# GNN aggregation layer followed by a routed mixture-of-experts feed-forward block

A Trainium2 kernel in raw Bass, and a series of changes to it. Each change is traced through the code, then its result is given.

The kernel normalizes rows of 128 tokens, multiplies them by the GNN weights, aggregates over the adjacency matrix, and then runs a shared feed-forward block and routed experts. Each engine has its own instruction stream, and counting semaphores order the streams. In the first loop over `t`, the tensor engine transposes a normalized tile into `bank[4 + t % 2]`, and the scalar and vector engines split it into `xnT_hi` and `xnT_lo`, each with two slots. `z_tile(t)` multiplies these into `bank[6 + t % 2]`, from which `z_high`, `z_low` and, for the first four tiles, `z_and_bias` read. Banks and slots are reused two tiles later, guarded by the counts `xnT_ps`, `xnT_hi_ok`, `xnT_lo_ok`, `z_ps`, `z_ok`, `bias_added` and `z_copied`.

## The inputs

The reference program's inputs, by name, type and shape:

~~~text
x: float32 [2048, 256]
adj: float32 [2048, 2048]
L0_gnn_W: float32 [256, 256]
L0_gnn_b: float32 [256]
L0_ffn_gate_w: float32 [8, 256]
L0_ffn_w1: float32 [8, 1024, 256]
L0_ffn_w2: float32 [8, 256, 1024]
L0_ffn_w3: float32 [8, 1024, 256]
L0_ffn_sw1: float32 [1024, 256]
L0_ffn_sw2: float32 [256, 1024]
~~~

## The kernel

This version passes the check below. Parts that the changes do not touch are left out, as marked.

~~~python
from contextlib import ExitStack
import concourse.bass as bass
from concourse import mybir
F32 = mybir.dt.float32
F32R = mybir.dt.float32r
BF16 = mybir.dt.bfloat16
I32 = mybir.dt.int32
U32 = mybir.dt.uint32
ALU = mybir.AluOpType
ACT = mybir.ActivationFunctionType
AX_X = mybir.AxisListType.X
P = 128
BANK = 512
EPS = 1e-5
def gnn_moe(nc, x_in, adj_t, w_in, b_in, gate_t, experts, sw1_t, sw2_t, out):
    N, D = out.shape
    E = gate_t.shape[1]
    I = sw1_t.shape[1]
    NT = N // P
    KD = D // P
    NI = I // P
    QT = BANK // P
    NQ = NT // QT
    CJ = 2
    NC = NT // CJ
    RAW = 4
    TURN = NT - 4
    AR = 4
    HALF = 2 * P
    NB = 2 * NQ * NI
    STEPS = NT + E - 1
    WCOL = experts.shape[2]
    W2AT = 2 * KD * I
    EC = 12
    ECW = WCOL // EC
    ER = 4
    EP = [0, W2AT // 4, W2AT, WCOL]
    EUP = W2AT // ECW
    IH = I // BANK
    assert KD == 2 and IH == 2 and NT == NQ * QT and RAW % 2 == 0 and NC % RAW == 0
    ROW = D + 2
    REGION = N + P
    SPARE = E * REGION
    sorted_x = nc.dram_tensor("sorted_x", (SPARE + P, ROW), F32, kind="Internal").ap()
    XR = 4
# ... lines 46 to 48 left out
    def place(name, shape, dtype, at=None):
        n = size[dtype]
        for k in shape[1:]:
            n *= k
        n = (n + 31) // 32 * 32
        where = top if at is None else at
        t = nc.alloc_sbuf_tensor_at(name, shape, dtype, offset=where[0])
        where[0] += n
        assert where[0] <= nc.sbuf_usable_end, (name, where[0])
        return t
    resid = place("resid", [P, NT, D], F32)
    y_at = [top[0]]
    rows = place("rows", [P, NT, ROW], F32)
    norm = rows[:, :, 0:D]
    xfT_hi = place("xfT_hi", [P, 2, KD, BANK], F32R)
    xfT_lo = place("xfT_lo", [P, 2, KD, BANK], F32R)
    y_rows = place("y_rows", [P, STEPS, D], F32, y_at)
    assert y_at[0] <= top[0]
    gel = place("gel", [P, 2, HALF], F32)
    gel_hi = place("gel_hi", [P, 2, HALF], F32R)
    gel_lo = place("gel_lo", [P, 2, HALF], F32R)
    xs = place("xs", [P, XR, ROW], F32)
    pad_row = place("pad_row", [P, ROW], F32)
    xsT_hi = place("xsT_hi", [P, KD, P], F32R)
    xsT_lo = place("xsT_lo", [P, KD, P], F32R)
    ident = place("ident", [P, P], F32)
    ident_r = place("ident_r", [P, P], F32R)
    ones = place("ones", [P, P], BF16)
    before = place("before", [P, P], BF16)
    gate_r = place("gate_r", [P, KD, 2 * E], F32R)
    gate_out = place("gate_out", [P, BANK], F32)
    gate_raw = place("gate_raw", [P, KD, E], F32)
    e_less = place("e_less", [P, NT, E], F32)
    k128 = place("k128", [P, E, NT], F32)
    s_iota = place("s_iota", [P, STEPS, E], F32)
    upto = place("upto", [P, E, E], F32)
    eps = place("eps", [P, 1], F32)
    stats = place("stats", [P, QT, 6], F32)
    mv = place("mv", [P, QT, 2], F32)
    rstd = place("rstd", [P, QT], F32)
    std = place("std", [P, QT], F32)
    shift = place("shift", [P, QT], F32)
    deg = place("deg", [P, QT], F32)
    dinv2 = place("dinv2", [P, QT], F32)
    logit = place("logit", [P, NT, E], F32)
    top1 = place("top1", [P, QT], F32)
    choice = place("choice", [P, QT], F32)
    hot = place("hot", [P, QT, E], F32)
    hot_b = place("hot_b", [P, NT, E], BF16)
    r_a = place("r_a", [P, QT, E], F32)
    rank_base = place("rank_base", [P, E], F32)
    first_row = place("first_row", [P, E], F32)
    counts = place("counts", [P, E], F32)
    gap = place("gap", [P, E], F32)
    weight = place("weight", [P, 3, QT], F32)
    tiles = place("tiles", [P, E], F32)
    ends = place("ends", [P, E], F32)
    r_e = place("r_e", [P, E, NT], F32)
    r_s = place("r_s", [P, STEPS, E], F32)
    pos_f = place("pos_f", [P, QT], F32)
    fill_row = place("fill_row", [P, E], I32)
    step_row = place("step_row", [P, STEPS], I32)
    step_at = place("step_at", [P, STEPS], F32)
    pos = place("pos", [P, NT], U32)
    step_f = place("step_f", [P, STEPS], F32)
    step_chunks = place("step_chunks", [P, STEPS], I32)
    step_i = place("step_i", [P, STEPS], I32)
    step_slot = place("step_slot", [P, STEPS], I32)
    end_i = place("end_i", [P, E], I32)
    table_use = place("table_use", [P, 1], F32)
    row_token = place("row_token", [P, STEPS], U32)
# ... lines 120 to 148 left out
    LAST = (NQ - 2) * 2 * NI
    EARLY_RANKS_AT, STD_AT, THIRD_RANKS_AT, XF_AT, GATE_AT, RANKS_AT = 9, 8, 9, 10, 13, 16
    LATE_TANH_AT = 16
    DVE_AT = 26
    EARLY, MORE = 4, 8
    FIRST_ROWS = 3
    STORE_FROM = 3 * EC + ER
    with ExitStack() as ctx:
        bank = [ctx.enter_context(nc.psum_tensor(f"bank{i}", [P, BANK], F32)) for i in range(8)]
        def acc(q, it):
            return bank[(4 if q % 2 else 0) + it]
        def other(q):
            return 0 if q % 2 else 4
        def xf_bank(q, b):
            return bank[other(q + 1) + b]
        def gate_bank(q):
            return bank[4 if q == NQ - 1 else other(q + 1) + 2]
        def logit_in(q):
            return bank[(4, 0, 7, 5)[q]][:, 0:QT * 2 * E]
        def rank_in(q, first, n):
            at = QT * 2 * E + first
            return bank[(4, 0, 7, 5)[q]][:, at:at + n]
        def degree_in(q):
            return bank[other(q) + (3 if q > 0 else 1)][:, 0:QT]
        def up_bank(m):
            stage = min(m // (2 * NI), NQ - 2)
            return bank[(4 if m >= (2 * NQ - 1) * NI else other(stage + 1)) + m % 2]
        def shared_bank(hq, k):
            if hq % 2:
                return acc(min(hq // 2 + 1, NQ - 1), 2 + k)
            return bank[other(min(hq // 2, NQ - 2) + 1) + 2 + k]
        def sem(name):
            return ctx.enter_context(nc.semaphore(name))
# ... lines 182 to 260 left out
        def two_tiles(xfT, q, b):
            return xfT[:, q % 2, :, b * HALF:(b + 1) * HALF].rearrange("p k (t n) -> p t k n", t=2)
        def raw_at(e, c):
            slot = c % ER if isinstance(e, int) and e < 2 else c
            return slot, eraw[:, slot, :] if slot < ER else eraw_more[:, slot - ER, :]
        def raws_loaded(e, c):
            if isinstance(e, int) and e < 2:
                return (e * (EC // ER) + (c // ER + 1)) * 16
            return e * 16 + ((2 * (EC // ER) - 1) * 16 if c < ER else -16)
        def shared_piece(i, sw1, sw2):
            if i < 4:
                return sw1[:, i // 2, (i % 2) * BANK:(i % 2 + 1) * BANK]
            return sw2[:, 2 * (i - 4):2 * (i - 3)]
        def piece_bank(i):
            at = bank[(2, 3, 0, 1, 2, 3, 2, 3)[i]][:, :]
            return at if i < 4 else at.rearrange("p (a n) -> p a n", a=2)
        def xsT_in(s):
            if isinstance(s, int) and s == 0:
                return bank[1][:, 0:D]
            if isinstance(s, int) and s == 1:
                return bank[5][:, HALF:HALF + D]
            return bank[7][:, 0:D]
        block = ctx.enter_context(nc.Block())
        @block.sync
        def _(sp):
            def rows_of_x(first, last, loaded):
                sp.dma_start(resid[:, first:last, :], x_in[:, first:last, :]).then_inc(loaded, 16)
            def chunk(q, c, n):
                if n is not None:
                    sp.wait_ge(adj_lo_ok, (n - RAW + 1) * CJ)
                    sp.wait_ge(adj_counted, (n - RAW + 1) * CJ)
                src = adj_t[c * CJ * P:(c + 1) * CJ * P, bass.ds(q * BANK, BANK)]
                sp.dma_start(araw[:, c % RAW, :, :], src.rearrange("(j p) i -> p j i", p=P)
                             ).then_inc(adj_loaded[c % RAW], 16)
            rows_of_x(0, 1, x_first)
            rows_of_x(1, QT, x_loaded[0])
            rows_of_x(QT, 2 * QT, x_loaded[1])
            for c in range(NC):
                chunk(0, c, c if c >= RAW else None)
                if 1 <= c < NQ - 1:
                    rows_of_x((c + 1) * QT, (c + 2) * QT, x_loaded[c + 1])
            with sp.Fori(1, NQ) as q:
                for c in range(NC):
                    chunk(q, c, q * NC + c)
            def rows_of_out(first, last):
                sp.dma_start(out[first * P:last * P, :].rearrange("(t p) d -> p t d", p=P), resid[:, first:last, :]
                             ).then_inc(x2_stored, 16)
            sp.wait_ge(sh_free, NT // 2)
            rows_of_out(0, NT // 2)
            for e in range(E):
                for c in range(EC):
                    n = e * EC + c
                    if n == MORE:
                        sp.wait_ge(counted, 1)
                        for a in range(E):
                            row = sp.value_load(fill_row[0:1, a:a + 1], min_val=0, max_val=SPARE - P)
                            sp.dma_start(sorted_x[bass.ds(row, P), :], pad_row[:]).then_inc(filled, 16)
                    slot, to = raw_at(e, c)
                    if e == 2 and c == ER:
                        sp.wait_ge(sh_used, NB)
                    if e > 2:
                        sp.wait_ge(elo_ok, n - EC + 1)
                    elif n >= ER and slot < ER:
                        sp.wait_ge(elo_ok, n - ER + 1)
                    sp.dma_start(to, experts[e, :, c * ECW:(c + 1) * ECW]).then_inc(eraw_loaded[slot], 16)
                    if n == EC + 1:
                        sp.wait_ge(routed, 1)
                        sp.wait_ge(scattered, 16 * NT)
                        sp.wait_ge(filled, 16 * (E + 1))
                    if EC + 1 <= n < EC + 1 + FIRST_ROWS:
                        for i in range(n - EC - 1, n - EC):
                            row = sp.value_load(step_row[0:1, i:i + 1], min_val=0, max_val=SPARE)
                            sp.dma_start(xs[:, i, :], sorted_x[bass.ds(row, P), :]).then_inc(xs_loaded[i], 16)
                    if n == STORE_FROM:
                        sp.wait_ge(sh_free, 2 * 2 * NQ)
                    if STORE_FROM <= n < STORE_FROM + 3 * NT and (n - STORE_FROM) % 6 == 0:
                        t = NT // 2 + (n - STORE_FROM) // 6
                        rows_of_out(t, t + 1)
            sp.wait_ge(out_stored, 16 * STEPS)
        @block.gpsimd
        def _(pool):
            selfs = [0]
            def then_wait(ins):
                selfs[0] += 1
                ins.then_inc(pool_self, 1)
                pool.wait_ge(pool_self, selfs[0])
            then_wait(pool.memset(ident[:], 0.0))
            pool.affine_select(out=ident[:], in_=ident[:], compare_op=ALU.not_equal, fill=1.0, base=0,
                               pattern=[[-1, P]], channel_multiplier=1).then_inc(consts, 1)
            then_wait(pool.memset(pad_row[:], 0.0))
            pool.memset(pad_row[:, D:D + 1], float(2 * NT * P)).then_inc(consts, 1)
            pool.iota(rows[:, :, D:D + 1], pattern=[[P, NT], [0, 1]], base=0, channel_multiplier=1,
                      allow_small_or_imprecise_dtypes=True).then_inc(consts, 1)
            then_wait(pool.memset(ones[:], 1.0))
            pool.affine_select(out=before[:], in_=ones[:], compare_op=ALU.is_gt, fill=0.0, base=0,
                               pattern=[[1, P]], channel_multiplier=-1).then_inc(consts, 1)
            then_wait(pool.memset(upto[:], 1.0))
            pool.affine_select(out=upto[:], in_=upto[:], compare_op=ALU.is_ge, fill=0.0, base=0,
                               pattern=[[1, E], [-1, E]], channel_multiplier=0).then_inc(consts, 1)
# ... lines 360 to 370 left out
            def adj_lows(q, first, last):
                for j in range(first, last):
                    adj_low(j % (RAW * CJ), q * NT + j)
            def adj_low(u, n):
                pool.wait_ge(adj_hi_ok, n + 1)
                pool.tensor_tensor(a_lo[:, u % AR, :], araw[:, u // CJ, u % CJ, :],
                                   a_hi[:, u % AR, :].bitcast(F32), ALU.subtract).then_inc(adj_lo_ok, 1)
            def first_lows():
                for t in range(NT):
                    adj_low(t % (RAW * CJ), t)
            def shared_lows(first, n):
                if n == 0:
                    return
                def one(u, m):
                    pool.wait_ge(sh_hi, m + 1)
                    pool.tensor_tensor(gel_lo[:, u, :], gel[:, u, :], gel_hi[:, u, :].bitcast(F32),
                                       ALU.subtract).then_inc(sh_lo, 1)
                if n == 2:
                    for u in range(2):
                        one(u, first + u)
                else:
                    with pool.Fori(0, n // 2) as m:
                        for u in range(2):
                            one(u, m * 2 + (first + u))
            def expert_high(e, slot, h, loaded=ehi_loaded):
                src = experts[bass.ds(e, 1), :, :].rearrange("a p n -> (a p) n")
                pool.dma_start(ering[:, slot, 0, EP[h]:EP[h + 1]], src[:, EP[h]:EP[h + 1]]
                               ).then_inc(loaded[h], 16)
            def end_of(e):
                return pool.value_load(end_i[0:1, bass.ds(e, 1)], min_val=1, max_val=STEPS + 1)
            def low(e, slot, c, first=False):
                if c * ECW in EP:
                    h = EP.index(c * ECW)
                    if first:
                        pool.wait_ge(ehi_first[h], 16)
                    else:
                        pool.wait_ge(ehi_loaded[h], e * 16)
                raw_slot, raw = raw_at(e, c)
# ... lines 409 to 412 left out
            def expert(e, slot, last=None, ahead=None, next_at=EC - 3):
                for c in range(EC):
                    static = isinstance(e, int)
                    if c == EC // 4 and last is not None:
                        pool.wait_ge(steps_done, last)
                        if static:
                            low(e, slot, c)
                        expert_high(e, slot, 2)
                        if static:
                            continue
                    if c == next_at and ahead is not None:
                        pool.wait_ge(xsT_ps, ahead)
                        if static:
# ... lines 426 to 452 left out
                expert_high(0, 0, h, ehi_first)
                shared_lows(LAST + 2 + 2 * h, 2)
            shared_lows(LAST + 8, 2)
            pool.wait_ge(ln_ready, 2 * NT)
            for h in range(3):
                expert_high(1, 1, h)
            for i in range(QT):
                scatter(2, i, i + 1)
                shared_lows(LAST + 10 + 2 * i, 2)
            for i in range(QT):
                scatter(3, i, i + 1)
                shared_lows(LAST + 18 + 2 * i, 2)
            pool.wait_ge(elo_ok, MORE)
            for c in range(MORE, EC):
                low(0, 0, c, True)
            pool.wait_ge(routed, 1)
            expert(1, 1, ahead=end_of(0), next_at=EC - 1)
            with pool.Fori(1, E // 2 - 1) as pair:
                for u in range(2):
                    expert(pair * 2 + u, u, end_of(pair * 2 + (u - 2)), ahead=end_of(pair * 2 + (u - 1)))
            expert(E - 2, 0, end_of(E - 4), ahead=end_of(E - 3))
            expert(E - 1, 1, end_of(E - 3))
            pool.wait_ge(x2_stored, 16 * (1 + NT // 2))
            for s in range(STEPS):
                pool.wait_ge(token_ok, s + 1)
                pool.wait_ge(y_ok, s + 1)
                pool.indirect_dma_start(out=out, out_offset=bass.IndirectOffsetOnAxis(ap=row_token[:, s:s + 1], axis=0),
                                        in_=y_rows[:, s, :], in_offset=None, bounds_check=NT * P - 1,
                                        oob_is_err=False, compute_op=ALU.add).then_inc(out_stored, 16)
        @block.scalar
        def _(act):
            act.dma_start(w_raw[:], w_in.rearrange("(k p) n -> p k n", p=P)).then_inc(w_loaded, 16)
            def load_table(function):
                act.activation(table_use[:], eps[:], function)
            def stds(k, first=0, last=QT):
                act.wait_ge(var_ready, QT * k + last)
                act.activation(std[:, first:last], mv[:, first:last, 1], ACT.Sqrt, bias=eps[:, 0:1]
                               ).then_inc(std_ready, 1)
            def scaled_rows(t, k):
                act.wait_ge(scale_ready, k)
                act.activation(norm[:, t, :], resid[:, t, :], ACT.Identity, bias=shift[:, t % QT:t % QT + 1],
                               scale=rstd[:, t % QT:t % QT + 1]).then_inc(ln_ready, 1)
            def xn_high(t):
                act.wait_ge(xnT_ps, t + 1)
                if t >= 2:
                    act.wait_ge(z_ps, t - 1)
                act.activation(xnT_hi[:, t % 2], bank[4 + t % 2][:, 0:D].rearrange("p (k n) -> p k n", k=KD),
                               ACT.Copy).then_inc(xnT_hi_ok, 1)
            def z_high(t):
                act.wait_ge(z_ps, t + 1)
                act.activation(zz[:, t, 0, :], bank[6 + t % 2][:, 0:D], ACT.Copy).then_inc(z_hi_ok, 1)
                if t >= QT:
                    act.activation(norm[:, t, :], bank[6 + t % 2][:, 0:D], ACT.Copy).then_inc(z_copied, 1)
            def adj_high(u, loads, used):
                act.wait_ge(adj_loaded[u // CJ], loads * 16)
                if used is not None:
                    act.wait_ge(agg_tile, used)
                act.activation(a_hi[:, u % AR, :], araw[:, u // CJ, u % CJ, :], ACT.Copy).then_inc(adj_hi_ok, 1)
            act.wait_ge(dve_consts, 1)
            load_table(ACT.Sqrt)
            stds(0, 0, 1)
            act.wait_ge(w_loaded, 16)
            act.activation(w_hi[:], w_raw[:], ACT.Copy).then_inc(split_hi, 1)
            act.dma_start(bias[:], b_in.rearrange("(a d) -> a d", a=1).partition_broadcast(P)
                          ).then_inc(bias_loaded, 16)
            xn_high(0)
            stds(0, 1, QT)
            act.wait_ge(consts, 1)
            act.activation(ident_r[:], ident[:], ACT.Copy).then_inc(split_hi, 1)
            xn_high(1)
            LATER = (6, 9)
            for t in range(NT):
                z_high(t)
                if t != 2 and t + 2 < NT:
                    xn_high(4 if t == 3 else t + 2)
                if t % QT == 1 and 1 < t // QT + 1 < NQ:
                    stds(t // QT + 1)
                adj_high(t % (RAW * CJ), t // (RAW * CJ) + 1, t - AR + 1 if t >= AR else None)
                if t == 1:
                    stds(1)
                if t == 3:
                    xn_high(5)
                if QT <= t + 3 < NT:
                    scaled_rows(t + 3, (t + 3) // QT)
                if t == LATER[0]:
                    act.dma_start(gate_raw[:], gate_t.rearrange("(k p) n -> p k n", p=P)).then_inc(gate_loaded, 16)
                    act.dma_start(sw1_raw[:], sw1_t.rearrange("(k p) n -> p k n", p=P)).then_inc(shared_loaded, 16)
                elif t == LATER[1]:
                    act.dma_start(sw2_raw[:], sw2_t.rearrange("(k p) n -> p k n", p=P)).then_inc(shared_loaded, 16)
            def adj_highs(q, first, last):
                for j in range(first, last):
                    n = q * NT + j
                    adj_high(n % (RAW * CJ), n // (RAW * CJ) + 1, n - AR + 1)
            def copy_sums(q):
                act.wait_ge(agg_sum, q + 1)
                for it in range(QT):
                    act.activation(agg[:, it, :], acc(q, it)[:, 0:D], ACT.Copy).then_inc(agg_copied, 1)
            def tanh_of_z(q):
                act.wait_ge(z_top_ok, q + 1)
                act.activation(weight[:, 1, :], weight[:, 0, :], ACT.Tanh, scale=0.5).then_inc(tanh_ok, 1)
            def xfT_highs(q):
                for b in range(2):
                    act.wait_ge(xfT_ps, 2 * q + b + 1)
                    act.activation(two_tiles(xfT_hi, q, b),
                                   xf_bank(q, b)[:, :].rearrange("p (t k n) -> p t k n", t=2, k=KD),
                                   ACT.Copy).then_inc(xfT_hi_ok, 1)
            def shared_blocks(first, n):
                def one(u, m, early):
                    act.wait_ge(sh_ps, m + 1)
                    if not early:
                        act.wait_ge(sh_lo, m - 1)
# ... lines 564 to 567 left out
                    act.activation(gel_hi[:, u, :], gel[:, u, :], ACT.Copy).then_inc(sh_hi, 1)
                skip = 2 if first == 0 else 0
                for m in range(skip):
                    one(m, m, True)
                if n - skip == 2:
                    for u in range(2):
                        one(u, first + skip + u, False)
                else:
                    with act.Fori(0, (n - skip) // 2) as m:
                        for u in range(2):
                            one(u, m * 2 + (first + skip + u), False)
            def split_gate():
                act.wait_ge(gate_loaded, 16)
                act.activation(gate_r[:, :, 0:E], gate_raw[:], ACT.Copy).then_inc(split_hi, 1)
            def shared_piece_high(i):
# ... lines 583 to 585 left out
                if i >= 4:
                    act.wait_ge(sw_lo_ok, i - (3 if i < 6 else 1))
                raw = shared_piece(i, sw1_raw, sw2_raw)
                act.activation(piece_bank(i), raw, ACT.Copy)
# ... lines 590 to 592 left out
            for q in range(1, NQ):
                if q == 1:
                    split_gate()
                for j in range(AR, NT - 1):
                    adj_highs(q, j, j + 1)
                    if q == 1 and AR + 2 <= j < AR + 10:
                        shared_piece_high(j - AR - 2)
                    if j == AR + 3:
                        stds(NQ + q - 1)
                    if AR + 4 <= j < AR + 6:
                        for i in range(2):
# ... lines 604 to 617 left out
            shared_blocks(LAST, STD_AT)
            stds(2 * NQ - 1)
            tanh_of_z(NQ - 2)
            shared_blocks(LAST + STD_AT, XF_AT - STD_AT)
# ... lines 622 to 626 left out
            def load_rows(s, u):
                row = act.value_load(step_row[0:1, bass.ds(s, 1)], min_val=0, max_val=SPARE)
                act.dma_start(xs[:, u, :], sorted_x[bass.ds(row, P), :]).then_inc(xs_loaded[u], 16)
            def rows_high(n):
                act.wait_ge(xsT_ps, n)
                act.activation(xsT_hi[:], xsT_in(n - 1).rearrange("p (k n) -> p k n", k=KD), ACT.Copy
                               ).then_inc(xsT_hi_ok, 1)
            def silus(s):
                for h in range(IH):
                    act.wait_ge(up_ps, s * IH + (h + 1))
                    act.activation(sil[:, h * BANK:(h + 1) * BANK], bank[h][:, :], ACT.Silu).then_inc(silu_ok, 1)
            def y_copy(s):
                act.wait_ge(steps_done, s + 2)
                act.activation(y_rows[:, bass.ds(s, 1), :].rearrange("p a d -> p (a d)"), bank[6][:, 0:D],
                               ACT.Copy).then_inc(y_copied, 1)
# ... lines 642 to 670 left out
        def _(dve):
            selfs = [0]
            def chained(ins):
                selfs[0] += 1
                ins.then_inc(dve_self, 1)
            def settle():
                dve.wait_ge(dve_self, selfs[0])
            dve.memset(eps[:], EPS).then_inc(dve_consts, 1)
            def statistics(tiles_of, first, last):
                for i in range(first, last):
                    chained(dve.bn_stats(stats[:, i, :], resid[:, tiles_of[i], :]))
            def aggregates(first=0, last=QT):
                settle()
                for i in range(first, last):
                    dve.bn_aggr(mv[:, i, :], stats[:, i, :]).then_inc(var_ready, 1)
            def variances(tiles_of):
                statistics(tiles_of, 0, QT)
                aggregates()
            def normalize(k, tiles_of, first=0, last=QT):
                dve.wait_ge(std_ready, k + 2 if k > 0 else 1 if first == 0 else 2)
                chained(dve.reciprocal(rstd[:, first:last], std[:, first:last]))
                settle()
# ... lines 693 to 695 left out
            def scales(k):
                dve.wait_ge(std_ready, k + 2)
                dve.wait_ge(ln_ready, k * QT)
                chained(dve.reciprocal(rstd[:], std[:]))
                settle()
                dve.scalar_tensor_tensor(shift[:], mv[:, :, 0], -1.0, rstd[:], ALU.mult, ALU.mult
                                         ).then_inc(scale_ready, 1)
            def group(q):
                return range(q * QT, (q + 1) * QT)
            def xn_low(t):
                dve.wait_ge(xnT_hi_ok, t + 1)
                dve.tensor_tensor(xnT_lo[:, t % 2], bank[4 + t % 2][:, 0:D].rearrange("p (k n) -> p k n", k=KD),
                                  xnT_hi[:, t % 2].bitcast(F32), ALU.subtract).then_inc(xnT_lo_ok, 1)
            def z_low(t):
                dve.wait_ge(z_hi_ok, t + 1)
                if t >= QT:
                    dve.wait_ge(z_copied, t + 1 - QT)
                dve.tensor_tensor(zz[:, t, 1, :], bank[6 + t % 2][:, 0:D], zz[:, t, 0, :].bitcast(F32),
                                  ALU.subtract).then_inc(z_ok, 1)
            def z_and_bias(t):
                if t == 0:
                    dve.wait_ge(bias_loaded, 16)
                dve.tensor_tensor(norm[:, t, :], bank[6 + t % 2][:, 0:D], bias[:], ALU.add).then_inc(bias_added, 1)
            def add_bias(q):
                dve.wait_ge(z_copied, q * QT)
                for t in group(q):
                    dve.tensor_tensor(norm[:, t, :], norm[:, t, :], bias[:], ALU.add).then_inc(bias_added, 1)
            def count_chunk(q, r, loads, n, first):
                dve.wait_ge(adj_loaded[r], loads * 16)
                into = count[:, q % 2, :, :]
                if first:
                    dve.tensor_scalar(into, araw[:, r, :, :], 0.0, None, ALU.not_equal).then_inc(adj_counted, CJ)
                else:
                    dve.wait_ge(adj_counted, n * CJ)
                    dve.scalar_tensor_tensor(into, araw[:, r, :, :], 0.0, into, ALU.not_equal, ALU.add
                                             ).then_inc(adj_counted, CJ)
            dve.wait_ge(x_first, 16)
            statistics(group(0), 0, 1)
            aggregates(0, 1)
            normalize(0, group(0), 0, 1)
            dve.wait_ge(w_loaded, 16)
            dve.wait_ge(split_hi, 1)
            dve.tensor_tensor(w_lo[:], w_raw[:], w_hi[:].bitcast(F32), ALU.subtract).then_inc(split_lo, 1)
            dve.wait_ge(x_loaded[0], 16)
            statistics(group(0), 1, 2)
            xn_low(0)
            statistics(group(0), 2, QT)
            aggregates(1, QT)
            normalize(0, group(0), 1, QT)
            xn_low(1)
            for t in range(NT):
                g, i = t // QT + 1, t % QT
                z_low(t)
                if t != 2 and t + 2 < NT:
                    xn_low(4 if t == 3 else t + 2)
                if i == 1 and g < NQ:
                    scales(g)
                if 0 < t < QT:
                    z_and_bias(t)
                if i == 0 and g < NQ:
                    if g == 1:
                        dve.wait_ge(x_loaded[g], 16)
                        dve.wait_ge(ln_ready, QT)
                    statistics(group(g), 0 if g == 1 else 2, QT)
                    aggregates()
                    if t == 0:
                        z_and_bias(0)
                elif i == QT - 1 and g + 1 < NQ:
                    dve.wait_ge(x_loaded[g + 1], 16)
                    statistics(group(g + 1), 0, 2)
                if t % CJ == CJ - 1:
                    c = t // CJ
                    count_chunk(0, c % RAW, c // RAW + 1, c, c == 0)
                if t == 3:
                    xn_low(5)
            def split_gate():
                dve.wait_ge(split_hi, 3)
                dve.tensor_tensor(gate_r[:, :, E:2 * E], gate_raw[:], gate_r[:, :, 0:E].bitcast(F32),
                                  ALU.subtract).then_inc(split_lo, 1)
            def shared_pieces(first, last):
                for i in range(first, last):
                    dve.wait_ge(sw_hi_ok, i + 1)
                    dve.tensor_tensor(shared_piece(i, sw1_lo, sw2_r[:, :, 1, :]), piece_bank(i),
                                      shared_piece(i, sw1_hi, sw2_r[:, :, 0, :]).bitcast(F32),
                                      ALU.subtract).then_inc(sw_lo_ok, 1)
            def count_chunks(q, first, last):
                for c in range(first, last):
                    n = q * NC + c
                    count_chunk(q, c % RAW, n // RAW + 1, n, c == 0)
            def inverse_degree(q):
                dve.wait_ge(deg_ps, q + 1)
                chained(dve.tensor_scalar(deg[:], degree_in(q), 1.0, None, ALU.max))
                settle()
                dve.reciprocal(dinv2[:], deg[:]).then_inc(dinv_ok, 1)
            def first_products(q):
                dve.wait_ge(dinv_ok, q + 1)
                dve.wait_ge(bias_added, (q + 1) * QT)
                for it, t in enumerate(group(q)):
                    dve.wait_ge(agg_copied, q * QT + it + 1)
                    low = acc(q, it)[:, D:2 * D]
                    chained(dve.scalar_tensor_tensor(low, low, dinv2[:, it:it + 1], norm[:, t, :], ALU.mult, ALU.add))
            def finish_gnn(q):
                settle()
                for it in range(QT):
# ... lines 800 to 814 left out
            def copy_gate(q):
                dve.wait_ge(gate_ps, q + 1)
                dve.tensor_copy(gate_out[0:2 * E, :], gate_bank(q)[0:2 * E, :]).then_inc(gate_copied, 1)
            def logits(q):
                def part(w):
                    return logit_in(q).rearrange("p (t n) -> p t n", t=QT)[:, :, w * E:(w + 1) * E]
# ... lines 821 to 834 left out
            def step(ins):
                chained(ins)
                settle()
            def over_e(ap):
                return ap.rearrange("p (t a) -> p t a", a=1).to_broadcast([P, QT, E])
            def per_e(ap, n):
                return ap.rearrange("p (a e) -> p a e", a=1).to_broadcast([P, n, E])
# ... lines 842 to 852 left out
            def read_ranks(q):
                dve.wait_ge(rank_ps, q + 1)
                step(dve.tensor_tensor(r_a[:], rank_in(q, 0, QT * E).rearrange("p (t e) -> p t e", e=E),
                                       per_e(rank_base[:], QT), ALU.add))
                dve.tensor_tensor(rank_base[:], rank_in(q, QT * E, E), rank_base[:], ALU.add).then_inc(rank_read, 1)
# ... lines 858 to 874 left out
            for q in range(1, NQ):
# ... lines 876 to 883 left out
                if q == 1:
                    shared_pieces(1, 3)
                else:
                    add_bias(q)
                count_chunks(q, 3, RAW)
# ... lines 889 to 987 left out
            def y_add(s):
                dve.wait_ge(y_copied, s + 1)
                y = y_rows[:, bass.ds(s, 1), :].rearrange("p a d -> p (a d)")
                dve.tensor_tensor(y, bank[6][:, D:2 * D], y, ALU.add).then_inc(y_ok, 1)
# ... lines 992 to 1008 left out
        def _(pe):
            def transposes(into, source):
                for k in range(KD):
                    ins = pe.transpose(into[:, k * P:(k + 1) * P], source[:, k * P:(k + 1) * P], ident[:])
                return ins
            def keep_clock_up(n):
                for _ in range(n):
                    pe.transpose(bank[0][:, 0:P], ident[:], ident[:])
            def xn_transpose(t):
                pe.wait_ge(ln_ready, t + 1)
                if t >= 2:
                    pe.wait_ge(xnT_lo_ok, t - 1)
                transposes(bank[4 + t % 2], norm[:, t, :]).then_inc(xnT_ps, 1)
            def z_tile(t):
                pe.wait_ge(xnT_lo_ok, t + 1)
                if t >= 2:
                    pe.wait_ge(z_ok, t - 1)
                    if t - 2 < QT:
                        pe.wait_ge(bias_added, t - 1)
                    else:
                        pe.wait_ge(z_copied, t - 1 - QT)
                n = 0
# ... lines 1031 to 1036 left out
            def agg_part(q, j, s, n, first=False):
                pe.wait_ge(adj_lo_ok, n + 1)
                zt = zz[:, bass.ds(j, 1), :, :].rearrange("p a h d -> p (a h d)")
                for it in range(QT):
                    if first and q == 1 and it == 1:
                        pe.wait_ge(dinv_ok, 1)
                    if first and q >= 2 and it == 0:
                        pe.wait_ge(agg_free, (q - 1) * QT)
                    if first and q >= 2 and it == 2:
                        pe.wait_ge(sh_free, (2 * (q - 2) + 1) * 2)
                    pe.matmul(acc(q, it)[:, :], a_hi[:, s, it * P:(it + 1) * P], zt,
                              start=first, stop=False)
                    ins = pe.matmul(acc(q, it)[:, 0:D], a_lo[:, s, it * P:(it + 1) * P], zt[:, 0:D],
                                    start=False, stop=False)
                ins.then_inc(agg_tile, 1)
            def agg_end(q):
                for it in range(QT):
                    ins = pe.matmul(acc(q, it)[:, :], ident_r[:], zz[:, q * QT + it, :, :].rearrange("p h d -> p (h d)"),
                                    start=False, stop=True)
                ins.then_inc(agg_sum, 1)
            def degrees(q):
                pe.wait_ge(adj_counted, (q + 1) * NT)
                for it in range(QT):
                    for j in range(CJ):
                        ins = pe.matmul(degree_in(q)[:, it:it + 1], count[:, q % 2, j, it * P:(it + 1) * P],
                                        ones[:, 0:1], start=j == 0, stop=j == CJ - 1)
                ins.then_inc(deg_ps, 1)
            pe.wait_ge(consts, 1)
            keep_clock_up(18)
            xn_transpose(0)
            keep_clock_up(7)
            pe.wait_ge(split_lo, 1)
            for t in range(NT):
                z_tile(t)
                if t == 0:
                    keep_clock_up(5)
                    xn_transpose(1)
                if t != 2 and t + 2 < NT:
                    xn_transpose(4 if t == 3 else t + 2)
                if t == 0:
                    keep_clock_up(5)
                if t >= 2:
                    pe.wait_ge(z_ok, t - 1)
                    agg_part(0, t - 2, (t - 2) % AR, t - 2, t == 2)
                if t == 3:
                    xn_transpose(5)
            for t in range(NT - 2, NT):
                pe.wait_ge(z_ok, t + 1)
                agg_part(0, t, t % AR, t)
            pe.wait_ge(consts, 4)
            degrees(0)
            pe.wait_ge(z_copied, NT - QT)
            agg_end(0)
            def agg_quarter(q):
                for u in range(AR):
                    agg_part(q, u, u, q * NT + u, u == 0)
                with pe.Fori(1, TURN // AR) as c:
                    for u in range(AR):
                        agg_part(q, c * AR + u, u, c * AR + (q * NT + u))
                xf_transposes(q - 1)
                for j in range(TURN, NT):
                    agg_part(q, j, j % AR, q * NT + j)
                agg_end(q)
            def xf_transposes(q):
                pe.wait_ge(agg_free, (q + 1) * QT)
                if q == 0:
                    pe.wait_ge(sw_lo_ok, 4)
                elif q < NQ - 1:
                    pe.wait_ge(pos_ok, q)
                for it in range(QT):
                    t = q * QT + it
                    pe.wait_ge(ln_ready, NT + t + 1)
                    ins = transposes(xf_bank(q, it // 2)[:, (it % 2) * D:(it % 2 + 1) * D], norm[:, t, :])
                    if it % 2:
                        ins.then_inc(xfT_ps, 1)
# ... lines 1112 to 1144 left out
            def shared_down(m):
                hq, ib = m // NI, m % NI
                if ib == 0 and hq % 2:
                    pe.wait_ge(agg_free, QT * min(hq // 2 + 2, NQ))
                    pe.wait_ge(rank_read, min(hq // 2 + 1, NQ - 1))
                    if hq == 2 * NQ - 1:
                        pe.wait_ge(sh_free, (hq - 1) * 2)
                elif ib == 0:
                    pe.wait_ge(gate_copied, min(hq // 2 + 1, NQ - 1))
                    pe.wait_ge(dinv_ok, min(hq // 2 + 2, NQ))
                    if hq > 0:
                        pe.wait_ge(sh_free, (hq if hq < 2 * (NQ - 1) else hq - 1) * 2)
                pe.wait_ge(sh_lo, m + 1)
                for k in range(2):
# ... lines 1159 to 1163 left out
            def shared(first, n, between={}, to_end=True):
                for m in range(first, first + n + (2 if to_end else 0)):
                    if m - first in between:
                        between[m - first]()
# ... lines 1168 to 1182 left out
            def rows_transpose(s, u, loads):
                pe.wait_ge(xs_loaded[u], loads * 16)
                transposes(xsT_in(s), xs[:, u, 0:D]).then_inc(xsT_ps, 1)
# ... lines 1186 to 1215 left out
            def hid_transposes(s):
                for h in range(IH):
                    pe.wait_ge(hid_ok, s * IH + (h + 1))
                    if h == 1 and isinstance(s, int) and s == 0:
                        pe.wait_ge(xsT_lo_ok, 2)
                    for k in range(NI // IH):
# ... lines 1222 to 1248 left out
            def one_step(s, u, loads):
                up(s)
                if u == 1:
                    pe.wait_ge(sh_free, 2 * 2 * NQ)
                if loads is not None:
                    rows_transpose(s + 1, (u + 1) % XR, loads)
                else:
                    pe.transpose(bank[7][:, 0:P], ident[:], ident[:]).then_inc(xsT_ps, 1)
                down(s - 1)
                hid_transposes(s)
# ... lines 1259 to 1261 left out
            for s in range(STEPS - 2, STEPS):
                one_step(s, s % XR, (s + 1) // XR + 1 if s + 1 < STEPS else None)
            down(STEPS - 1)
def kernel(x, adj, L0_gnn_W, L0_gnn_b, L0_ffn_gate_w, L0_ffn_w1, L0_ffn_w2, L0_ffn_w3, L0_ffn_sw1, L0_ffn_sw2):
    import numpy as np
    import concourse.bacc as bacc
    from concourse.bass_utils import run_bass_kernel_spmd
    def by_rows(w):
        e, r, n = w.shape
        return w.reshape(e, r // P, P, n).transpose(0, 2, 1, 3).reshape(e, P, -1)
# ... lines 1272 to 1286 left out
    args = [nc.dram_tensor(k, v.shape, mybir.dt.from_np(v.dtype), kind="ExternalInput").ap()
            for k, v in arrays.items()]
    out = nc.dram_tensor("out", np.asarray(x).shape, F32, kind="ExternalOutput").ap()
# ... lines 1290 to 1293 left out
~~~

## The check

Each version is built for the chip and then run in the instruction-level simulator with its race detector on. The run must end, and the outputs must be finite and agree with the reference within bounds. A version can fail by a data race (a PSUM bank conflict among them), a semaphore race, a deadlock, NaN or inf, wrong values, a read of memory that it has not written, or a refusal by the build. The simulator fills memory that was never written with NaN and refuses most reads of bytes that still belong to an earlier tile.

## Change 1, to the kernel above

~~~diff
--- before.py
+++ after.py
@@ -87,6 +87,7 @@
     mv = place("mv", [P, QT, 2], F32)
     rstd = place("rstd", [P, QT], F32)
     std = place("std", [P, QT], F32)
+    last_word = place("last_word", [P, 1], F32)
     shift = place("shift", [P, QT], F32)
     deg = place("deg", [P, QT], F32)
     dinv2 = place("dinv2", [P, QT], F32)
@@ -479,6 +480,8 @@
                 pool.indirect_dma_start(out=out, out_offset=bass.IndirectOffsetOnAxis(ap=row_token[:, s:s + 1], axis=0),
                                         in_=y_rows[:, s, :], in_offset=None, bounds_check=NT * P - 1,
                                         oob_is_err=False, compute_op=ALU.add).then_inc(out_stored, 16)
+            then_wait(pool.memset(last_word[:], 2.718))
+            then_wait(pool.tensor_tensor(last_word[:], last_word[:], last_word[:], ALU.pow))
         @block.scalar
         def _(act):
             act.dma_start(w_raw[:], w_in.rearrange("(k p) n -> p k n", p=P)).then_inc(w_loaded, 16)
@@ -746,28 +749,24 @@
             for t in range(NT):
                 g, i = t // QT + 1, t % QT
                 z_low(t)
-                if t != 2 and t + 2 < NT:
-                    xn_low(4 if t == 3 else t + 2)
+                if t + 2 < NT:
+                    xn_low(t + 2)
+                if t < QT:
+                    z_and_bias(t)
                 if i == 1 and g < NQ:
                     scales(g)
-                if 0 < t < QT:
-                    z_and_bias(t)
                 if i == 0 and g < NQ:
                     if g == 1:
                         dve.wait_ge(x_loaded[g], 16)
                         dve.wait_ge(ln_ready, QT)
                     statistics(group(g), 0 if g == 1 else 2, QT)
                     aggregates()
-                    if t == 0:
-                        z_and_bias(0)
                 elif i == QT - 1 and g + 1 < NQ:
                     dve.wait_ge(x_loaded[g + 1], 16)
                     statistics(group(g + 1), 0, 2)
                 if t % CJ == CJ - 1:
                     c = t // CJ
                     count_chunk(0, c % RAW, c // RAW + 1, c, c == 0)
-                if t == 3:
-                    xn_low(5)
             def split_gate():
                 dve.wait_ge(split_hi, 3)
                 dve.tensor_tensor(gate_r[:, :, E:2 * E], gate_raw[:], gate_r[:, :, 0:E].bitcast(F32),
@@ -1071,15 +1070,13 @@
                 if t == 0:
                     keep_clock_up(5)
                     xn_transpose(1)
-                if t != 2 and t + 2 < NT:
-                    xn_transpose(4 if t == 3 else t + 2)
+                if t + 2 < NT:
+                    xn_transpose(t + 2)
                 if t == 0:
                     keep_clock_up(5)
                 if t >= 2:
                     pe.wait_ge(z_ok, t - 1)
                     agg_part(0, t - 2, (t - 2) % AR, t - 2, t == 2)
-                if t == 3:
-                    xn_transpose(5)
             for t in range(NT - 2, NT):
                 pe.wait_ge(z_ok, t + 1)
                 agg_part(0, t, t % AR, t)
~~~

The change puts the `xn_low` and `xn_transpose` calls in plain order of `t` on the vector and tensor engines, moves `z_and_bias(0)` ahead of the statistics, and appends a memset and a `pow` on a new buffer `last_word`. Two things are to be checked: whether every `xnT_hi_ok` wait can be met with `xn_high` in its old order, and whether `last_word` is written before `pow` reads it.

The scalar engine still calls `xn_high(4)` and `xn_high(5)` at `t == 3`, awaiting `xnT_ps` 5 and 6. The tensor engine now issues `xn_transpose(4)` at `t == 2` and `xn_transpose(5)` at `t == 3`. The first needs `xnT_lo_ok` 3 from `xn_low(2)` and `ln_ready` 5 from `scaled_rows(4, 1)`, a scalar call of `t == 1`. On the vector engine `xn_low(4)` at `t == 2` awaits `xnT_hi_ok` 5, so it stands until the scalar engine has passed `z_high(3)`. That call needs `z_tile(3)`, whose counts `xnT_lo_ok` 4, `z_ok` 2 and `bias_added` 2 come from `xn_low(3)`, `z_low(1)` and `z_and_bias(1)` at `t == 1`. Each edge leads to earlier work, so every count is reached.

`then_wait` adds one to `selfs[0]` and one to `pool_self`, then makes Pool wait for that total. The memset of all 128 rows of `last_word` has therefore finished before `pow` is issued, and `pow` yields a finite value.

Verdict: it passes the check.

Result: the version passed the check.

## Change 2, on top of change 1

This one passes the check and is taken as given; a later change starts from it.

~~~diff
--- before.py
+++ after.py
@@ -87,7 +87,6 @@
     mv = place("mv", [P, QT, 2], F32)
     rstd = place("rstd", [P, QT], F32)
     std = place("std", [P, QT], F32)
-    last_word = place("last_word", [P, 1], F32)
     shift = place("shift", [P, QT], F32)
     deg = place("deg", [P, QT], F32)
     dinv2 = place("dinv2", [P, QT], F32)
@@ -480,8 +479,6 @@
                 pool.indirect_dma_start(out=out, out_offset=bass.IndirectOffsetOnAxis(ap=row_token[:, s:s + 1], axis=0),
                                         in_=y_rows[:, s, :], in_offset=None, bounds_check=NT * P - 1,
                                         oob_is_err=False, compute_op=ALU.add).then_inc(out_stored, 16)
-            then_wait(pool.memset(last_word[:], 2.718))
-            then_wait(pool.tensor_tensor(last_word[:], last_word[:], last_word[:], ALU.pow))
         @block.scalar
         def _(act):
             act.dma_start(w_raw[:], w_in.rearrange("(k p) n -> p k n", p=P)).then_inc(w_loaded, 16)
~~~

## Change 3, on top of change 2

~~~diff
--- before.py
+++ after.py
@@ -758,6 +758,8 @@
                         dve.wait_ge(ln_ready, QT)
                     statistics(group(g), 0 if g == 1 else 2, QT)
                     aggregates()
+                    if t == 0:
+                        z_and_bias(0)
                 elif i == QT - 1 and g + 1 < NQ:
                     dve.wait_ge(x_loaded[g + 1], 16)
                     statistics(group(g + 1), 0, 2)
@@ -1067,13 +1069,15 @@
                 if t == 0:
                     keep_clock_up(5)
                     xn_transpose(1)
-                if t + 2 < NT:
-                    xn_transpose(t + 2)
+                if t != 2 and t + 2 < NT:
+                    xn_transpose(4 if t == 3 else t + 2)
                 if t == 0:
                     keep_clock_up(5)
                 if t >= 2:
                     pe.wait_ge(z_ok, t - 1)
                     agg_part(0, t - 2, (t - 2) % AR, t - 2, t == 2)
+                if t == 3:
+                    xn_transpose(5)
             for t in range(NT - 2, NT):
                 pe.wait_ge(z_ok, t + 1)
                 agg_part(0, t, t % AR, t)
~~~

The change returns the tensor engine's `xn_transpose` calls to their earlier order and adds a `z_and_bias(0)` call after `aggregates()` at `t == 0`. Two things are to be checked: whether `xn_low(4)` at `t == 2` can be reached by `xn_transpose(4)` and `xn_high(4)` without a cycle, and whether each `bias_added` wait in `z_tile` still means that its bank has been read.

The vector engine's `xn_low(4)` at `t == 2` awaits `xnT_hi_ok` 5. `xn_transpose(4)` and `xn_high(4)` stand at `t == 3`, behind `z_tile(3)` and `z_high(3)`. `z_tile(3)` awaits `xnT_lo_ok` 4, `z_ok` 2 and `bias_added` 2, which vector calls up to `t == 1` supply. No circle closes.

In the version it starts from, `if t < QT:` already calls `z_and_bias(0)`. The added line reads `bank[6]` a second time, behind `statistics` and `aggregates()`. The first call has by then raised `bias_added` to 1. With `xnT_lo_ok` 3 from `xn_low(2)` and `z_ok` 1 from `z_low(0)`, that frees `z_tile(2)` to write `bank[6]`. The second read waits only for `bias_loaded`, so nothing orders it against that write. The Trainium skill's page "PSUM — Partial Sum Buffer" states that two engines on one bank and quadrant at once raise an error and corrupt reads. The surplus count also frees `z_tile(3)` before `z_and_bias(1)` has read `bank[7]`, one iteration later.

Verdict: it fails with a data race.

Result: the version failed with a data race.

~~~text
PsumBankConflict: PSUM bank conflict (core 0): DVE READ(bank6) and the earlier PE WRITE(bank6) both use PSUM bank 6, partitions 0-31, and nothing orders them: the earlier instruction is PE instruction #61 and engine DVE is only synchronized with PE instructions through #42. Two engines may not access one 2048-byte PSUM bank within the same 32-partition quadrant at the same time, reads included and whether or not their bytes overlap (here partitions 0-127 on PE and 0-127 on DVE): the bank is one single-ported RAM per partition and the hardware does not arbitrate. On trn2 the NEFF runs to completion and NRT reports TRAINIUM_NC_ERROR_TYPE_PSUM_COLLISION (NRT_EXEC_COMPLETED_WITH_ERR, code 1004), a colliding read can return corrupted data and a colliding Activation or DVE write is mostly dropped; measured for every pairing of a PE write, an Activation read or write and a DVE read or write in one block, clean across quadrants and across banks. Order the two with a semaphore wait, or put them on different banks. (neuron-cc's scheduler fences such pairs, in a pass concourse does not run; Tile serializes the accesses to each PSUM bank.)
[cut]
~~~

## Change 4, on top of change 1

~~~diff
--- before.py
+++ after.py
@@ -526,15 +526,11 @@
             LATER = (6, 9)
             for t in range(NT):
                 z_high(t)
-                if t != 2 and t + 2 < NT:
-                    xn_high(4 if t == 3 else t + 2)
-                if t % QT == 1 and 1 < t // QT + 1 < NQ:
+                if t + 2 < NT:
+                    xn_high(t + 2)
+                if t % QT == 1 and t // QT + 1 < NQ:
                     stds(t // QT + 1)
                 adj_high(t % (RAW * CJ), t // (RAW * CJ) + 1, t - AR + 1 if t >= AR else None)
-                if t == 1:
-                    stds(1)
-                if t == 3:
-                    xn_high(5)
                 if QT <= t + 3 < NT:
                     scaled_rows(t + 3, (t + 3) // QT)
                 if t == LATER[0]:
~~~

The change makes the scalar engine call `xn_high(t + 2)` in every iteration that has such a tile and folds `stds(1)` into the general `stds` condition. Two things are to be checked: whether `xnT_hi` slots are rewritten by `xn_high` only after `z_tile` has read them, and whether `stds(1)` still raises `std_ready` before `scales(1)` and `scaled_rows(4, 1)` depend on it.

`xn_high(t)` writes slot `t % 2` of `xnT_hi` and first awaits `z_ps` `t - 1`, the count of `z_tile(t - 2)`. The Trainium skill's page "TensorE: Matmul & The Clock Gate" states that matmuls complete in program order, so that count covers all the tile's reads of the slot. For `xn_high(4)` at `t == 2` it is 3, which `z_high(2)` awaits just ahead. The vector engine's read in `xn_low(2)` is covered too: `xn_transpose(4)` awaits `xnT_lo_ok` 3, and `xn_high(4)` awaits that transpose by `xnT_ps` 5. The transpose is issued at `t == 2`, and its `ln_ready` 5 comes from `scaled_rows(4, 1)` at `t == 1`, so the wait ends.

`stds(1)` awaits `var_ready` 8, which is 1 + 3 + 4 from the `aggregates` calls up to the vector engine's `t == 0`. As the third `stds` call it raises `std_ready` to 3. `scales(1)` awaits 3 and raises `scale_ready` to 1, and `scaled_rows(4, 1)` stands later in the same scalar iteration.

Verdict: it passes the check.

Result: the version passed the check.

## Change 5, to the kernel above

~~~diff
--- before.py
+++ after.py
@@ -758,8 +758,6 @@
                         dve.wait_ge(ln_ready, QT)
                     statistics(group(g), 0 if g == 1 else 2, QT)
                     aggregates()
-                    if t == 0:
-                        z_and_bias(0)
                 elif i == QT - 1 and g + 1 < NQ:
                     dve.wait_ge(x_loaded[g + 1], 16)
                     statistics(group(g + 1), 0, 2)
~~~

The change removes the `z_and_bias(0)` call that the vector engine made after `aggregates()` at `t == 0`. Two things are to be checked: whether `bias_added` can reach every count that `z_tile` and `first_products` await, and whether `bias` and `norm[:, 0, :]` hold the right data, with `bias_loaded` awaited, before they are read.

`z_and_bias` is now called only under `if 0 < t < QT:`, for tiles 1 to 3, so the loop raises `bias_added` to 3. `z_tile(2)`, `z_tile(3)` and `z_tile(4)` await 1, 2 and 3 and can pass. `z_tile(5)` awaits 4, which no call raises ahead of the vector engine's `z_low(5)`, and that call awaits `z_hi_ok` 6, which needs `z_tile(5)`. That circle closes only at `t == 5`.

The scalar engine's `act.dma_start(bias[:], ...)` fills `bias` and raises `bias_loaded` to 16 when the data has landed. `dve.wait_ge(bias_loaded, 16)` stands in `z_and_bias` under `if t == 0:`, so the removed call was the one that executed it. `z_and_bias(1)` skips it and reads `bias[:]`. The waits before it at `t == 1` are `z_hi_ok` 2, `xnT_hi_ok` 4, `std_ready` 3, `ln_ready` 4 and the `dve_self` total of `settle()`, all raised by compute engines, which do not hold back for this DMA. The read is unordered with the load and comes four tiles before the circle. `norm[:, 0, :]` also never receives its bias sum.

Verdict: it fails with a data race.

Result: the version failed with a data race.

~~~text
RaceCondition: Single-core race (core 0)
READ(bias_126) without proper synchronization with prior op WRITE(bias_126) that updates bias_loaded to 16, but this READ only waited on bias_loaded >= 0. The prior op is SDMA packets on HWDGE queue of Activation (qActDynamicHW) engines 0,1,2,3,4,5,6,7,8,9,10,11,12,13,14,15 (#1 on engine 0).
Prior Instruction I-1367 : ACT DMACopy out=[dt.float32@bias_126_set:[[256, 128], [1, 256]]] in=[dt.float32@in_gnn_b_set:[[0, 128], [1, 256]]] queue=qActDynamicHW mode=Copy oob_is_err=True cce_op=AluOpType.bypass single_packet=False ant_dge_precooked=True  update:S[bias_loaded]+=16
[cut]
~~~
